# A change to a kernel

A Trainium2 kernel in raw Bass for eight cores. Each change is traced through the code before it is run; then its result is given, and at the end why.

## The reference

~~~python
import numpy as np
import jax
import jax.numpy as jnp
def _softmax(x, axis=-1):
    return jax.nn.softmax(x, axis=axis)
def _gelu(x):
    return jax.nn.gelu(x, approximate=True)
def _silu(x):
    return jax.nn.silu(x)
def _sigmoid(x):
    return jax.nn.sigmoid(x)
def _layernorm(x, axis=-1, eps=1e-5):
    m = jnp.mean(x, axis=axis, keepdims=True)
    v = jnp.var(x, axis=axis, keepdims=True)
    return (x - m) / jnp.sqrt(v + eps)
def _scatter_add(tgt, idx, src, axis=0):
    return tgt.at[idx].add(src)
def _segment_sum(src, seg, n):
    return jax.ops.segment_sum(src, seg, n)
kernel_name = 'mk_recurrent_d1_jaxref_2048_9c1908'
def setup_inputs(seed: int = 0):
    np.random.seed(seed)
    _w = jnp.asarray
    def _L0_attn_setup():
        import jax, jax.numpy as jnp
        import numpy as np
        B, T, FEATS, HEAD = (2, 2048, 2048, 16)
        DIM_HEAD = FEATS // HEAD
        EPS = float(jnp.finfo(jnp.float32).eps)
        def _rms_norm(u, g):
            return u * jax.lax.rsqrt(jnp.mean(u * u, axis=-1, keepdims=True) + EPS) * g
        key = jax.random.key(seed)
        kx, kw = jax.random.split(key)
        x = jax.random.normal(kx, (B, T, FEATS), dtype=jnp.float32)
        W = jax.random.normal(kw, (FEATS, FEATS), dtype=jnp.float32) / np.sqrt(FEATS)
        g1 = jnp.ones((DIM_HEAD,), dtype=jnp.float32)
        g2 = jnp.ones((DIM_HEAD,), dtype=jnp.float32)
        g3 = jnp.ones((DIM_HEAD,), dtype=jnp.float32)
        return {'x': x, 'W': W, 'g1': g1, 'g2': g2, 'g3': g3}
    _L0_attn_in = _L0_attn_setup()
    def _L0_ffn_setup():
        import jax, jax.numpy as jnp
        import numpy as np
        HIDDEN = 2048
        INTER = 8192
        B, S = (4, 1024)
        def _qmatmul(x, w_int8, scale):
            y = jnp.einsum('bsh,ho->bso', x, w_int8.astype(x.dtype))
            return y * scale
        key = jax.random.key(seed)
        ks = jax.random.split(key, 7)
        x = jax.random.normal(ks[0], (B, S, HIDDEN), dtype=jnp.float32)
        w_gate = jax.random.randint(ks[1], (HIDDEN, INTER), -128, 128, dtype=jnp.int32).astype(jnp.int8)
        w_up = jax.random.randint(ks[2], (HIDDEN, INTER), -128, 128, dtype=jnp.int32).astype(jnp.int8)
        w_down = jax.random.randint(ks[3], (INTER, HIDDEN), -128, 128, dtype=jnp.int32).astype(jnp.int8)
        s_gate = jax.random.uniform(ks[4], (INTER,), dtype=jnp.float32) * 0.02 + 0.001
        s_up = jax.random.uniform(ks[5], (INTER,), dtype=jnp.float32) * 0.02 + 0.001
        s_down = jax.random.uniform(ks[6], (HIDDEN,), dtype=jnp.float32) * 0.02 + 0.001
        return {'x': x, 'w_gate': w_gate, 'w_up': w_up, 'w_down': w_down, 's_gate': s_gate, 's_up': s_up, 's_down': s_down}
    _L0_ffn_in = _L0_ffn_setup()
    _d = {
        "L0_attn_x": _L0_attn_in["x"],
        "L0_attn_W": _L0_attn_in["W"],
        "L0_attn_g1": _L0_attn_in["g1"],
        "L0_attn_g2": _L0_attn_in["g2"],
        "L0_attn_g3": _L0_attn_in["g3"],
        "L0_ffn_w_gate": _L0_ffn_in["w_gate"],
        "L0_ffn_w_up": _L0_ffn_in["w_up"],
        "L0_ffn_w_down": _L0_ffn_in["w_down"],
        "L0_ffn_s_gate": _L0_ffn_in["s_gate"],
        "L0_ffn_s_up": _L0_ffn_in["s_up"],
        "L0_ffn_s_down": _L0_ffn_in["s_down"],
    }
    _x0 = _d["L0_attn_x"]
    _d["L0_attn_x"] = jax.random.normal(jax.random.fold_in(jax.random.key(seed), 1), (4, 2048, 2048), dtype=_x0.dtype)
    del _x0
    return _d
def reference(L0_attn_x, L0_attn_W, L0_attn_g1, L0_attn_g2, L0_attn_g3, L0_ffn_w_gate, L0_ffn_w_up, L0_ffn_w_down, L0_ffn_s_gate, L0_ffn_s_up, L0_ffn_s_down):
    def _L0_attn_ref(x, W, g1, g2, g3):
        import jax, jax.numpy as jnp
        import numpy as np
        B, T, FEATS, HEAD = (2, 2048, 2048, 16)
        DIM_HEAD = FEATS // HEAD
        EPS = float(jnp.finfo(jnp.float32).eps)
        def _rms_norm(u, g):
            return u * jax.lax.rsqrt(jnp.mean(u * u, axis=-1, keepdims=True) + EPS) * g
        Bb, Tt, C = x.shape
        sqrt_d = jnp.asarray(DIM_HEAD ** 0.5, dtype=x.dtype)
        w = (x @ W.T).reshape(Bb, Tt, HEAD, DIM_HEAD).transpose(0, 2, 1, 3)
        q = _rms_norm(w, g1)
        k = _rms_norm(w, g2)
        v = _rms_norm(w, g3)
        att = jnp.einsum('bhid,bhjd->bhij', q, k) / sqrt_d
        score = jax.nn.softmax(att, axis=-1) + jax.nn.softmax(att, axis=-2)
        y = jnp.einsum('bhij,bhjd->bihd', score, v).reshape(Bb, Tt, C)
        return y @ W
    def _L0_ffn_ref(x, w_gate, w_up, w_down, s_gate, s_up, s_down):
        import jax, jax.numpy as jnp
        import numpy as np
        HIDDEN = 2048
        INTER = 8192
        B, S = (4, 1024)
        def _qmatmul(x, w_int8, scale):
            y = jnp.einsum('bsh,ho->bso', x, w_int8.astype(x.dtype))
            return y * scale
        gate = jax.nn.silu(_qmatmul(x, w_gate, s_gate))
        up = _qmatmul(x, w_up, s_up)
        fuse = gate * up
        return _qmatmul(fuse, w_down, s_down)
    x = L0_attn_x
    xn = _layernorm(x, axis=-1)
    s = _L0_attn_ref(xn, L0_attn_W, L0_attn_g1, L0_attn_g2, L0_attn_g3)
    g = _silu(_L0_ffn_ref(xn, L0_ffn_w_gate, L0_ffn_w_up, L0_ffn_w_down, L0_ffn_s_gate, L0_ffn_s_up, L0_ffn_s_down))
    x = x + s * g
    return x
~~~

## The kernel

This version passes the check below. Parts that the changes do not touch are left out, as marked.

~~~python
import numpy as np
import ml_dtypes
import concourse.bass as bass
import concourse.mybir as mybir
from concourse.bass_utils import run_bass_kernel_spmd
from contextlib import ExitStack
F32 = mybir.dt.float32
BF16 = mybir.dt.bfloat16
I8 = mybir.dt.int8
AF = mybir.ActivationFunctionType
AX = mybir.AxisListType
ALU = mybir.AluOpType
KB = 1024
NTB = 16
NH = 16
NT = 2048
NC = 2048
ITOT = 8192
SEMAPHORES = (
    "ident_in", "small_in", "consts_set", "gq_set",
    "x_in0", "x_in1", "x_in2",
    "ln_part", "ln_mean", "ln_set", "ln_rstd", "xn_set", "xn_turned", "xnT_set",
# ... lines 23 to 30 stand in the diff
)
def build():
    nc = bass.Bass("TRN2", target_bir_lowering=False)
    x_in = nc.dram_tensor("x_in", [NT, NC], F32, kind="ExternalInput")
    wt_in = nc.dram_tensor("wt_in", [NC, NC], F32, kind="ExternalInput")
    ws_in = nc.dram_tensor("ws_in", [NC, NC], F32, kind="ExternalInput")
    g1_in = nc.dram_tensor("g1_in", [128, 1], F32, kind="ExternalInput")
    g2_in = nc.dram_tensor("g2_in", [128, 1], F32, kind="ExternalInput")
    g3_in = nc.dram_tensor("g3_in", [128, 1], F32, kind="ExternalInput")
    wgu_in = nc.dram_tensor("wgu_in", [64, 128, 2, 16, 128], I8, kind="ExternalInput")
# ... lines 41 to 45 left out
    out_hbm = nc.dram_tensor("out", [1024, NC], F32, kind="ExternalOutput")
    f_dram = nc.dram_tensor("f_dram", [NH, 1024], F32, kind="Internal")
    s_dram = nc.dram_tensor("s_dram", [1024, NC], BF16, kind="Internal")
    base = (nc.sbuf_base + 31) & ~31
    def sb(name, shape, dtype, off):
        return nc.alloc_sbuf_tensor_at(name, shape, dtype, offset=base + off)
    xnT_lo = sb("xnT_lo", [128, 16, 1024], BF16, 0)
# ... lines 53 to 62 stand in the diff
    dsc = [sb(f"dsc{i}", [128, 512], F32, 20 * KB + i * 2 * KB) for i in range(2)]
    dsl = [sb(f"dsl{i}", [128, 512], F32, 24 * KB + i * 2 * KB) for i in range(2)]
    outs_t = [sb(f"outs_t{i}", [128, 512], F32, 28 * KB + i * 2 * KB) for i in range(2)]
    x_t = [sb(f"x_t{i}", [128, 2048], F32, o)
           for i, o in enumerate((160 * KB, 168 * KB, 192 * KB))]
    xn_t = [sb(f"xn_t{i}", [128, 2048], BF16, 176 * KB + i * 4 * KB) for i in range(2)]
# ... lines 69 to 80 stand in the diff
    gv = sb("gv", [128, 4], F32, sml + 64)
    ln_part = [sb(f"ln_part{i}", [128, 4, 6], F32, sml + 640 + 128 * i) for i in range(2)]
    ln_mv = [sb(f"ln_mv{i}", [128, 2], F32, sml + 96 + 32 * i) for i in range(2)]
    ln_sb = [sb(f"ln_sb{i}", [128, 2], F32, sml + 160 + 448 * i) for i in range(2)]
# ... lines 85 to 91 stand in the diff
    rmsS = [sb(f"rmsS{i}", [128, 4], F32, sml + 896 + 32 * i) for i in range(2)]
    rsv = [sb(f"rsv{i}", [128, 8], F32, sml + 960 + 32 * i) for i in range(2)]
    sgv = sb("sgv", [128, 64], F32, sml + 1024)
# ... lines 95 to 100 stand in the diff
        sem = {n: ctx.enter_context(nc.semaphore(n)) for n in SEMAPHORES}
        x_ld = [sem["x_in0"], sem["x_in1"], sem["x_in2"]]
        wt_ld = [ctx.enter_context(nc.semaphore(f"wt_in{i}")) for i in range(8)]
        ws_ld = [ctx.enter_context(nc.semaphore(f"ws_in{i}")) for i in range(16)]
        wgu_ld = [ctx.enter_context(nc.semaphore(f"wgu_in{i}")) for i in range(4)]
        wd_ld = [ctx.enter_context(nc.semaphore(f"wd_in{i}")) for i in range(8)]
# ... lines 107 to 123 left out
        SLOTS = 24
        def row_block(row):
            return (row + 8) % 16
        def slot_of(s):
            if s < 16:
                return 8 + s // 2, 8 * (s % 2)
# ... lines 130 to 141 stand in the diff
            def turn_xn(tb, grp):
                t.wait_ge(sem["xn_set"], tb + 1)
                if 4 * tb + grp >= 2:
                    t.wait_ge(sem["xnT_set"], 4 * tb + grp - 1)
                bank = 6 + grp % 2
                for kk in range(4):
                    k = grp * 4 + kk
                    mm = t.matmul(
                        PS[:, bank * 512 + kk * 128: bank * 512 + (kk + 1) * 128],
                        xn_t[tb % 2][:, 128 * k:128 * (k + 1)], ident[:, :],
                        start=True, stop=True)
                mm.then_inc(sem["xn_turned"], 1)
            for tb in range(4):
                for grp in range(4):
                    turn_xn(tb, grp)
            for i, (tb, q) in enumerate(UNITS):
# ... lines 158 to 160 left out
                pofs = unit_bank(i)
                for k in range(16):
                    if tb == 0 and k % 8 == 0:
                        t.wait_ge(wt_ld[2 * q + k // 8], 16)
                    lhsT = (xnT_lo[:, k, 128 * tb:128 * (tb + 1)] if tb < 8
                            else xnT_t[tb % 2][:, k, :])
                    mm = t.matmul(PS[:, pofs:pofs + 512], lhsT,
                                  whT[:, k, 512 * q:512 * (q + 1)],
                                  start=(k == 0), stop=(k == 15))
                mm.then_inc(sem["w_done"], 1)
# ... lines 171 to 201 stand in the diff
                    if h == 0 and s == 17:
                        t.wait_ge(sem["rn_set"], 64)
                    if SLOTS * h + s >= 2:
                        t.wait_ge(sem["exp_done"], SLOTS * h + s - 1)
                    rb, first = slot_of(s)
                    for n in range(2):
                        mm = t.matmul(
                            PS[:, 1024 * (s % 2) + 512 * n:1024 * (s % 2) + 512 * (n + 1)],
                            rnTq[h % 2][:, rb, :],
                            rnT[h % 2][:, first + 4 * n:first + 4 * (n + 1), :],
                            start=True, stop=True)
# ... lines 213 to 219 stand in the diff
                                              E[:, e_slot(h, row), 128 * jb:128 * (jb + 1)],
                                              ones_c[:, :], start=(row == 0), stop=(row == 7))
# ... lines 222 to 231 stand in the diff
                    t.wait_ge(sem["s_staged"], tb - 1)
                for fc in range(16):
                    if tb == 0:
                        t.wait_ge(ws_ld[fc], 32)
                        if fc == 15:
                            t.wait_ge(sem["y_set"], NH)
                    lhsT = rn[:, fc, 128 * tb:128 * (tb + 1)]
                    for n in range(4):
                        mm = t.matmul(
                            PS[:, pofs + 512 * n:pofs + 512 * (n + 1)],
# ... lines 242 to 259 stand in the diff
                             start=(k == 0), stop=(k == 15))
                for k in range(16):
                    mm = t.matmul(PS[:, pg + 512:pg + 1024], w[:, 1, k, :],
                                  xnT_lo[:, k, 512 * half:512 * (half + 1)],
                                  start=(k == 0), stop=(k == 15))
                mm.then_inc(sem["gu_done"], 1)
            for oc in range(4):
                for q in range(12):
                    grp = 16 * oc + q
# ... lines 269 to 280 stand in the diff
                            mm.then_inc(sem["dn_group"], 1)
                for rt in range(8):
                    for q in range(12, 16):
                        grp = 16 * oc + q
# ... lines 285 to 294 stand in the diff
                            mm.then_inc(sem["dn_done"], 1)
                        elif rt == 7:
                            mm.then_inc(sem["dn_group"], 1)
        @block.vector
        def dve(v):
            def gains():
                v.wait_ge(sem["small_in"], 112)
                v.tensor_mul(gv[:, 2:3], gv[:, 0:1], gv[:, 1:2]).then_inc(sem["gq_set"], 1)
                v.wait_ge(sem["gq_set"], 1)
                v.tensor_scalar_mul(gv[:, 2:3], gv[:, 2:3], 0.08838834764831843).then_inc(sem["gq_set"], 1)
# ... lines 305 to 307 left out
                v.wait_ge(sem["shift_max"], 2)
                v.tensor_tensor(gr1[:, :], gr1[:, :], gr2[:, :], ALU.max).then_inc(sem["shift_max"], 1)
                v.wait_ge(sem["shift_max"], 3)
                v.reduce_max(shift[:, 0:1], gr1[:, :], axis=AX.X).then_inc(sem["shift_max"], 1)
                v.wait_ge(sem["shift_max"], 4)
                v.tensor_scalar(shift[:, 0:1], shift[:, 0:1], -(128.0 ** 0.5), 64.0,
# ... lines 314 to 319 stand in the diff
                    v.bn_stats(ln_part[tb % 2][:, c, :],
                               x_t[tb % 3][:, 512 * c:512 * (c + 1)]).then_inc(sem["ln_part"], 1)
                v.wait_ge(sem["ln_part"], 4 * tb + 4)
                if tb >= 2:
                    v.wait_ge(sem["xn_set"], tb - 1)
                v.bn_aggr(ln_mv[tb % 2][:, :], ln_part[tb % 2][:, :, :]).then_inc(sem["ln_mean"], 1)
# ... lines 326 to 328 left out
            def sums(i):
                v.wait_ge(sem["w_sq"], i + 1)
                v.reduce_sum(rmsS[i % 2][:, :],
                             bass.AP(w_sq[i % 2], 0, [[512, 128], [128, 4], [1, 128]]),
                             axis=AX.X).then_inc(sem["w_red"], 1)
            def norm(i):
                tb, q = UNITS[i]
                v.wait_ge(sem["w_rs"], 2 * i + 2)
                v.tensor_tensor(
                    bass.AP(rn, 4 * q * 2048 + tb * 128, [[32768, 128], [2048, 4], [1, 128]]),
                    bass.AP(PS, unit_bank(i), [[4096, 128], [128, 4], [1, 128]]),
                    bass.AP(rsv[i % 2], 0, [[8, 128], [1, 4], [0, 128]]),
                    ALU.mult).then_inc(sem["rn_set"], 1)
# ... lines 342 to 345 left out
                sums(i)
                if i >= 1:
                    norm(i - 1)
                if i % 4 == 3 and 7 <= i < 55:
                    stats((i - 7) // 4 + 4)
            def turned_and_scaled(h):
# ... lines 352 to 415 stand in the diff
            def scale_bank(i):
                oc, rt = divmod(i, 8)
                v.wait_ge(sem["dn_done"], i + 1)
                if i >= 2:
                    v.wait_ge(sem["dn_out"], i - 1)
                v.tensor_tensor(dsc[i % 2][:, :], PS[:, 512 * rt:512 * (rt + 1)],
                                sd_bc[:, 512 * oc:512 * (oc + 1)],
                                ALU.mult).then_inc(sem["dn_scaled"], 1)
            def gate_and_add(i):
                v.wait_ge(sem["dn_silu"], i + 1)
                v.wait_ge(sb_ld[i % 4], 16 * (i // 4 + 1))
                v.tensor_tensor(dsc[i % 2][:, :], dsl[i % 2][:, :], s_sb[i % 4][:, :],
                                ALU.mult).then_inc(sem["dn_gated"], 1)
# ... lines 429 to 432 left out
                v.tensor_tensor(outs_t[i % 2][:, :], dsc[i % 2][:, :], xr_t[i % 4][:, :],
                                ALU.add).then_inc(sem["dn_out"], 1)
            for oc in range(4):
                scale_bank(8 * oc)
                for rt in range(8):
                    if rt < 7:
                        scale_bank(8 * oc + rt + 1)
                    gate_and_add(8 * oc + rt)
        @block.scalar
        def act(s):
            s.dma_start(out=ident[:, :], in_=id_in.ap()).then_inc(sem["ident_in"], 16)
            s.dma_start(out=gv[:, 0:1], in_=g1_in.ap()).then_inc(sem["small_in"], 16)
            s.dma_start(out=gv[:, 1:2], in_=g2_in.ap()).then_inc(sem["small_in"], 16)
            s.dma_start(out=gv[:, 3:4], in_=g3_in.ap()).then_inc(sem["small_in"], 16)
            s.dma_start(out=gr1[:, :], in_=bass.AP(g1_in, 0, [[0, 128], [1, 128]])).then_inc(sem["small_in"], 16)
            s.dma_start(out=gr2[:, :], in_=bass.AP(g2_in, 0, [[0, 128], [1, 128]])).then_inc(sem["small_in"], 16)
            s.dma_start(out=sgv[:, :], in_=sg_in.ap()).then_inc(sem["small_in"], 16)
            s.dma_start(out=suv[:, :], in_=su_in.ap()).then_inc(sem["small_in"], 16)
            s.wait_ge(sem["consts_set"], 3)
            def normalize(tb):
                mv, sc = ln_mv[tb % 2], ln_sb[tb % 2]
                s.wait_ge(sem["ln_set"], tb + 1)
                s.activation(sc[:, 0:1], mv[:, 1:2], AF.Ln, bias=eps[:, 0:1],
                             scale=1.0).then_inc(sem["ln_rstd"], 1)
                s.wait_ge(sem["ln_rstd"], 3 * tb + 1)
                s.activation(sc[:, 0:1], sc[:, 0:1], AF.Exp, bias=0.0,
                             scale=-0.5).then_inc(sem["ln_rstd"], 1)
                s.wait_ge(sem["ln_rstd"], 3 * tb + 2)
                s.activation(sc[:, 1:2], mv[:, 0:1], AF.Identity, bias=0.0,
                             scale=sc[:, 0:1]).then_inc(sem["ln_rstd"], 1)
# ... lines 463 to 465 left out
                s.activation(xn_t[tb % 2][:, :], x_t[tb % 3][:, :], AF.Identity,
                             bias=sc[:, 1:2], scale=sc[:, 0:1]).then_inc(sem["xn_set"], 1)
            def root(i):
# ... lines 469 to 471 left out
                s.activation(rsv[i % 2][:, 0:4], rmsS[i % 2][:, :], AF.Ln, bias=eps[:, 1:2],
                             scale=1.0).then_inc(sem["w_rs"], 1)
                s.wait_ge(sem["w_rs"], 2 * i + 1)
                s.activation(rsv[i % 2][:, 0:4], rsv[i % 2][:, 0:4], AF.Exp, bias=0.0,
                             scale=-0.5).then_inc(sem["w_rs"], 1)
            def copy_xnT(tb, grp):
                bank = 6 + grp % 2
                s.wait_ge(sem["xn_turned"], 4 * tb + grp + 1)
                dst = (xnT_lo[:, 4 * grp:4 * (grp + 1), 128 * tb:128 * (tb + 1)] if tb < 8
                       else xnT_t[tb % 2][:, 4 * grp:4 * (grp + 1), :])
                s.copy(dst, PS[:, bank * 512:(bank + 1) * 512]).then_inc(sem["xnT_set"], 1)
            for tb in range(4):
                normalize(tb)
                for grp in range(4):
                    copy_xnT(tb, grp)
            for i in range(64):
                pofs = unit_bank(i)
# ... lines 489 to 491 left out
                s.activation(w_sq[i % 2][:, :], PS[:, pofs:pofs + 512], AF.Square,
                             bias=0.0, scale=128.0 ** -0.5).then_inc(sem["w_sq"], 1)
                for tile, grp in turned_behind(i):
                    copy_xnT(tile, grp)
                if i >= 1:
                    root(i - 1)
                if i % 4 == 1 and 9 <= i < 57:
# ... lines 499 to 521 stand in the diff
                s.wait_ge(sem["dn_scaled"], i + 1)
                if i >= 2:
                    s.wait_ge(sem["dn_gated"], i - 1)
                s.activation(dsl[i % 2][:, :], dsc[i % 2][:, :], AF.Silu,
                             bias=0.0, scale=1.0).then_inc(sem["dn_silu"], 1)
        @block.sync
        def sp_queue(y):
# ... lines 529 to 535 left out
            y.wait_ge(sem["rn_set"], 59)
            y.wait_ge(sem["xn_set"], NTB)
            def turn(h):
                y.dma_start_transpose(
                    out=rnT[h % 2][:, :, :], in_=rn[:, h, :]).then_inc(rnT_ld[h % 2], 16)
            turn(0)
# ... lines 542 to 552 stand in the diff
                if h + 1 < NH:
                    if h >= 1:
                        y.wait_ge(sem["att_done"], SLOTS * h)
                    turn(h + 1)
            for tb in range(8):
                y.wait_ge(sem["s_staged"], tb + 1)
                y.dma_start(out=s_dram[128 * tb:128 * (tb + 1), :],
# ... lines 560 to 566 stand in the diff
                oc, rt = divmod(i, 8)
                y.dma_start(out=xr_t[i % 4][:, :],
                            in_=x_in[128 * rt:128 * (rt + 1),
                                     512 * oc:512 * (oc + 1)]).then_inc(xr_ld[i % 4], 16)
                y.dma_start(out=s_sb[i % 4][:, :],
                            in_=s_dram[128 * rt:128 * (rt + 1),
# ... lines 573 to 575 left out
            for i in range(32):
                oc, rt = divmod(i, 8)
                y.wait_ge(sem["dn_out"], i + 1)
                y.dma_start(out=out_hbm[128 * rt:128 * (rt + 1), 512 * oc:512 * (oc + 1)],
# ... lines 580 to 585 left out
        def pool(g):
# ... lines 587 to 590 left out
            for i in range(8):
                q, kh = divmod(i, 2)
                if i >= 3:
                    g.wait_ge(wt_ld[i - 3], 16)
                g.dma_start(out=whT[:, 8 * kh:8 * kh + 8, 512 * q:512 * (q + 1)],
                            in_=wt_in[1024 * kh:1024 * (kh + 1),
# ... lines 597 to 626 stand in the diff
                    if seen % 16 == 0:
                        g.wait_ge(sem["dn_done"], seen // 2)
                    g.wait_ge(wd_ld[grp % 8], 16 * (grp // 8))
                g.dma_start(out=wdb[grp % 8][:, :, :],
                            in_=wd_in[grp, :, :, :]).then_inc(wd_ld[grp % 8], 16)
    return nc
# ... lines 633 to 637 left out
def kernel(L0_attn_x, L0_attn_W, L0_attn_g1, L0_attn_g2, L0_attn_g3,
# ... lines 639 to 652 left out
    wgu = np.ascontiguousarray(
# ... lines 654 to 656 left out
    sgv = np.ascontiguousarray(sg.reshape(64, 128).T)
    suv = np.ascontiguousarray(su.reshape(64, 128).T)
    ident = np.eye(128).astype(ml_dtypes.bfloat16)
    common = {
        "wt_in": wt, "ws_in": W, "g1_in": g1, "g2_in": g2, "g3_in": g3,
        "wgu_in": wgu, "wd_in": wd4, "sg_in": sgv, "su_in": suv,
# ... lines 663 to 679 left out
~~~

## The check

Each version is built for the chip and then run in the instruction-level simulator with its race detector on. The run must end, and the outputs must be finite and agree with the reference within bounds. A version can fail by a data race, a semaphore race, a deadlock, NaN or inf, wrong values, a read of memory that it has not written, or a refusal by the build. The simulator fills memory that was never written with NaN and refuses most reads of bytes that still belong to an earlier tile.

## Change 1, to the kernel above

~~~diff
--- before.py
+++ after.py
@@ -23,8 +23,8 @@
     "w_done", "w_sq", "w_red", "w_rs", "rn_set",
     "shift_max", "shift_set",
     "rnT_in0", "rnT_in1", "rnTq_set", "att_done", "exp_done",
-    "cs_done", "cs_copied", "s_all", "rs_set", "f_out", "f_in", "vv1_set",
-    "y1_done", "y1s_set", "y2_done", "y_set",
+    "cs_done", "cs_copied", "s_all", "rs_set", "f_out", "f_in", "z_set", "y_done", "y_set",
+    "early_gate", "early_up", "early_exp", "early_inv", "early_gated", "early_fused",
     "s_done", "s_staged", "s_out0", "s_out1",
     "sd_in", "gu_done", "silu_set", "fuse_set",
     "dn_group", "dn_done", "dn_scaled", "dn_silu", "dn_gated", "dn_out",
@@ -53,10 +53,13 @@
     rn = sb("rn", [128, 16, 2048], BF16, 32 * KB)
     whT = sb("whT", [128, 16, 2048], BF16, 96 * KB)
     E = sb("E", [128, 24, 1024], BF16, 96 * KB)
-    fuse = sb("fuse", [128, 64, 1024], BF16, 32 * KB)
-    wgu = [sb(f"wgu{i}", [128, 2, 16, 128], BF16, 168 * KB + i * 8 * KB) for i in range(4)]
-    wdb = [sb(f"wdb{i}", [128, 4, 512], BF16, 168 * KB + i * 4 * KB) for i in range(8)]
-    silu_t = [sb(f"silu_t{i}", [128, 512], F32, 160 * KB + 2 * KB * i) for i in range(2)]
+    fuse_a = sb("fuse_a", [128, 4, 1024], BF16, 192 * KB)
+    fuse_b = sb("fuse_b", [128, 2, 1024], BF16, 203 * KB)
+    fuse_c = sb("fuse_c", [128, 4, 1024], BF16, 152 * KB)
+    fuse_d = sb("fuse_d", [128, 54, 1024], BF16, 32 * KB)
+    wgu = [sb(f"wgu{i}", [128, 2, 16, 128], BF16, 160 * KB + i * 8 * KB) for i in range(4)]
+    wdb = [sb(f"wdb{i}", [128, 4, 512], BF16, 160 * KB + i * 4 * KB) for i in range(8)]
+    silu_t = [sb(f"silu_t{i}", [128, 512], F32, 140 * KB + 2 * KB * i) for i in range(2)]
     sd_bc = sb("sd_bc", [128, 2048], F32, 0)
     xr_t = [sb(f"xr_t{i}", [128, 512], F32, 8 * KB + i * 2 * KB) for i in range(4)]
     s_sb = [sb(f"s_sb{i}", [128, 512], BF16, 16 * KB + i * KB) for i in range(4)]
@@ -69,12 +72,11 @@
     xnT_t = [sb(f"xnT_t{i}", [128, 16, 128], BF16, 184 * KB + i * 4 * KB) for i in range(2)]
     rnT = [sb(f"rnT{i}", [128, 16, 128], BF16, 160 * KB + i * 4 * KB) for i in range(2)]
     rnTq = [sb(f"rnTq{i}", [128, 16, 128], BF16, 168 * KB + i * 4 * KB) for i in range(2)]
-    vv1 = sb("vv1", [128, 16, 128], BF16, 144 * KB)
-    escr = sb("escr", [128, 1024], BF16, 148 * KB)
-    f_bc = sb("f_bc", [128, 1024], F32, 152 * KB)
-    y1s = sb("y1s", [128, 1024], F32, 156 * KB)
+    f_bc = sb("f_bc", [128, 1024], F32, 144 * KB)
+    early_e = sb("early_e", [128, 512], F32, 148 * KB)
+    early_g = sb("early_g", [128, 512], F32, 150 * KB)
     ws = [sb(f"ws{i}", [128, 2048], BF16, o * KB) for i, o in enumerate(
-        (176, 180, 184, 188, 192, 196, 203, 160, 164))]
+        (160, 164, 168, 172, 128, 132, 136, 140))]
     w_sq = [sb(f"w_sq{i}", [128, 512], F32, 203 * KB + i * 2 * KB) for i in range(2)]
     s_stage = [sb(f"s_stage{i}", [128, 2048], BF16, 96 * KB + i * 4 * KB) for i in range(2)]
     sml = 200 * KB
@@ -85,7 +87,7 @@
     S1 = [sb(f"S1_{i}", [128, 16], F32, sml + 192 + 64 * i) for i in range(2)]
     S2 = [sb(f"S2_{i}", [128, 16], F32, sml + 320 + 64 * i) for i in range(2)]
     Sc = sb("Sc", [128, 16], F32, sml + 448)
-    rS = sb("rS", [128, 16], F32, sml + 512)
+    rS = [sb(f"rS{i}", [128, 16], F32, sml + o) for i, o in enumerate((512, 2880))]
     shift = sb("shift", [128, 2], F32, sml + 576)
     ones_c = sb("ones_c", [128, 1], BF16, sml)
     eps = sb("eps", [128, 2], F32, sml + 32)
@@ -95,6 +97,7 @@
     suv = sb("suv", [128, 64], F32, sml + 1280)
     ident = sb("ident", [128, 128], BF16, sml + 1536)
     gr1 = sb("gr1", [128, 128], F32, sml + 1792)
+    nsg = sb("nsg", [128, 16], F32, sml + 2816)
     gr2 = sb("gr2", [128, 128], F32, sml + 2304)
     with ExitStack() as ctx:
         PS = ctx.enter_context(nc.psum_tensor("PS", [128, 4096], F32))
@@ -130,12 +133,29 @@
             return s - 16, 0
         def e_slot(h, row):
             return (16 * h + row) % 24
-        def y_before(s):
-            return 3 * s - 2 * min(max(s - 17, 0), 4)
+        LATE_ROWS = 5
+        EARLY = 20
+        LATE_Y = (0,) * 5 + (2,) * 5 + (0,) * 14
+        MAIN_Y = (0,) * 14 + (3, 3, 3, 1, 1, 1, 1, 3, 3, 3)
+        FILL = (3,) * 5 + (1,) * 5 + (3,) * 4 + (0,) * 10
+        def wgu_place(blk):
+            return 2 + blk % 2 if blk < 10 else (blk - 8) % 4
+        def wgu_loads(blk):
+            return sum(wgu_place(b) == wgu_place(blk) for b in range(blk + 1))
+        def fuse_at(blk):
+            if blk < 4:
+                return fuse_a[:, blk, :]
+            if blk < 6:
+                return fuse_b[:, blk - 4, :]
+            if blk < 10:
+                return fuse_c[:, blk - 6, :]
+            return fuse_d[:, blk - 10, :]
+        def early_bank(u):
+            return 512 * (4, 0, 2, 4, 0)[u - 15] if u >= 15 else 2048
         def ws_half(fc, half):
-            if 7 <= fc < 14:
-                return rn[:, 2 * (fc - 7) + half, 1024:2048]
-            return ws[fc if fc < 7 else fc - 7][:, 1024 * half:1024 * (half + 1)]
+            if fc < 7 or fc == 15:
+                return rn[:, 2 * min(fc, 7) + half, 1024:2048]
+            return ws[fc - 7][:, 1024 * half:1024 * (half + 1)]
         @block.tensor
         def pe(t):
             t.wait_ge(sem["ident_in"], 16)
@@ -171,31 +191,40 @@
                 for tile, grp in turned_behind(i):
                     turn_xn(tile, grp)
             def y_matmul(h, m):
-                row, n = divmod(m % 32, 2)
+                row, n = divmod(m, 2)
+                if n == 0:
+                    t.wait_ge(sem["z_set"], 16 * h + row + 1)
+                if m == 0 and h >= 1:
+                    t.wait_ge(sem["y_set"], h)
+                mm = t.matmul(PS[:, 3072 + 512 * n:3584 + 512 * n],
+                              rn[:, h, 128 * row_block(row):128 * (row_block(row) + 1)],
+                              E[:, e_slot(h, row), 512 * n:512 * (n + 1)],
+                              start=(row == 0), stop=(row == 15))
+                if m == 31:
+                    mm.then_inc(sem["y_done"], 1)
+            def early_matmul(u, m):
+                blk, half = divmod(u, 2)
+                up, k = divmod(m, 16)
+                pofs = early_bank(u) + 512 * up
                 if m == 0:
-                    t.wait_ge(sem["cs_copied"], h + 1)
-                    if h == NH - 1:
-                        t.wait_ge(sem["exp_done"], SLOTS * NH)
-                if m == 32:
-                    t.wait_ge(sem["vv1_set"], h + 1)
-                    if h >= 1:
-                        t.wait_ge(sem["y_set"], h)
-                Eh = E[:, e_slot(h, row), 512 * n:512 * (n + 1)]
-                if m < 32:
-                    mm = t.matmul(PS[:, 2048 + 512 * n:2560 + 512 * n],
-                                  rn[:, h, 128 * row_block(row):128 * (row_block(row) + 1)], Eh,
-                                  start=(row == 0), stop=(row == 15))
-                    if m == 31:
-                        mm.then_inc(sem["y1_done"], 1)
-                else:
-                    mm = t.matmul(PS[:, 3072 + 512 * n:3584 + 512 * n],
-                                  vv1[:, row_block(row), :], Eh,
-                                  start=(row == 0), stop=(row == 15))
-                    if m == 63:
-                        mm.then_inc(sem["y2_done"], 1)
+                    t.wait_ge(wgu_ld[wgu_place(blk)], 16 * wgu_loads(blk))
+                    if u <= 15:
+                        t.wait_ge(sem["cs_copied"], u + 1)
+                    if u >= 1:
+                        t.wait_ge(sem["early_gated"], u if u <= 15 else u - 2)
+                elif m == 16 and u >= 1:
+                    t.wait_ge(sem["early_fused"], u if u <= 15 else u - 2)
+                mm = t.matmul(PS[:, pofs:pofs + 512], wgu[wgu_place(blk)][:, up, k, :],
+                              xnT_lo[:, k, 512 * half:512 * (half + 1)],
+                              start=(k == 0), stop=(k == 15))
+                if m == 15:
+                    mm.then_inc(sem["early_gate"], 1)
+                elif m == 31:
+                    mm.then_inc(sem["early_up"], 1)
             t.wait_ge(sem["consts_set"], 3)
             for h in range(NH):
                 t.wait_ge(sem["rnTq_set"], h + 1)
+                late, main, fill = 2 * (16 - LATE_ROWS), 0, 0
                 for s in range(SLOTS):
                     if h == 0 and s < 2:
                         t.wait_ge(sem["rn_set"], 60 + 2 * s)
@@ -213,7 +242,7 @@
                     mm.then_inc(sem["att_done"], 1)
                     if 17 <= s <= 20:
                         if s == 17 and h >= 1:
-                            t.wait_ge(sem["y1s_set"], h)
+                            t.wait_ge(sem["early_gated"], h)
                         for jb in range(2 * (s - 17), 2 * (s - 16)):
                             for row in range(8):
                                 mm = t.matmul(PS[:, 2048 + jb:2049 + jb],
@@ -222,10 +251,33 @@
                         if s == 20:
                             mm.then_inc(sem["cs_done"], 1)
                     if h >= 1:
-                        for m in range(y_before(s), y_before(s + 1)):
+                        for m in range(fill, fill + FILL[s]):
+                            early_matmul(h - 1, m)
+                        fill += FILL[s]
+                    if h >= 2:
+                        for m in range(late, late + LATE_Y[s]):
+                            y_matmul(h - 2, m)
+                        late += LATE_Y[s]
+                    if h >= 1:
+                        for m in range(main, main + MAIN_Y[s]):
                             y_matmul(h - 1, m)
-            for m in range(64):
+                        main += MAIN_Y[s]
+            t.wait_ge(sem["exp_done"], SLOTS * NH)
+            for m in range(32):
+                early_matmul(15, m)
+            for m in range(2 * (16 - LATE_ROWS), 32):
+                y_matmul(NH - 2, m)
+            for u in (16, 17):
+                for m in range(32):
+                    early_matmul(u, m)
+            for u in (18, 19):
+                for m in range(8 * (u - 18), 8 * (u - 17)):
+                    y_matmul(NH - 1, m)
+                for m in range(32):
+                    early_matmul(u, m)
+            for m in range(16, 32):
                 y_matmul(NH - 1, m)
+            t.wait_ge(sem["early_fused"], EARLY)
             for tb in range(8):
                 pofs = (tb % 2) * 2048
                 if tb >= 2:
@@ -242,18 +294,18 @@
                             lhsT, ws_half(fc, n // 2)[:, 512 * (n % 2):512 * (n % 2 + 1)],
                             start=(fc == 0), stop=(fc == 15))
                 mm.then_inc(sem["s_done"], 1)
-            for u in range(128):
+            for u in range(EARLY, 128):
                 blk, half = divmod(u, 2)
                 pg = (u % 4) * 1024
-                w = wgu[blk % 4]
+                w = wgu[wgu_place(blk)]
                 if half == 0:
-                    t.wait_ge(wgu_ld[blk % 4], 16 * (blk // 4 + 1))
-                if u == 0:
+                    t.wait_ge(wgu_ld[wgu_place(blk)], 16 * wgu_loads(blk))
+                if u == EARLY:
                     t.wait_ge(sem["s_staged"], 7)
-                elif u == 2:
+                elif u == EARLY + 2:
                     t.wait_ge(sem["s_staged"], 8)
-                elif u >= 4:
-                    t.wait_ge(sem["fuse_set"], u - 3)
+                elif u >= EARLY + 4:
+                    t.wait_ge(sem["fuse_set"], u - EARLY - 3)
                 for k in range(16):
                     t.matmul(PS[:, pg:pg + 512], w[:, 0, k, :],
                              xnT_lo[:, k, 512 * half:512 * (half + 1)],
@@ -269,12 +321,12 @@
                     t.wait_ge(wd_ld[grp % 8], 16 * (grp // 8 + 1))
                     for rt in range(8):
                         if grp == 0:
-                            t.wait_ge(sem["fuse_set"], 125 + rt // 2)
+                            t.wait_ge(sem["fuse_set"], 125 - EARLY + rt // 2)
                         elif q == 0:
                             t.wait_ge(sem["dn_scaled"], 8 * (oc - 1) + rt + 1)
                         for u in range(4):
                             mm = t.matmul(PS[:, 512 * rt:512 * (rt + 1)],
-                                          fuse[:, 4 * q + u, 128 * rt:128 * (rt + 1)],
+                                          fuse_at(4 * q + u)[:, 128 * rt:128 * (rt + 1)],
                                           wdb[grp % 8][:, u, :],
                                           start=(q == 0 and u == 0), stop=False)
                         if rt == 7:
@@ -285,10 +337,10 @@
                         if rt == 0:
                             t.wait_ge(wd_ld[grp % 8], 16 * (grp // 8 + 1))
                             if grp == 15:
-                                t.wait_ge(sem["fuse_set"], 128)
+                                t.wait_ge(sem["fuse_set"], 128 - EARLY)
                         for u in range(4):
                             mm = t.matmul(PS[:, 512 * rt:512 * (rt + 1)],
-                                          fuse[:, 4 * q + u, 128 * rt:128 * (rt + 1)],
+                                          fuse_at(4 * q + u)[:, 128 * rt:128 * (rt + 1)],
                                           wdb[grp % 8][:, u, :],
                                           start=False, stop=(q == 15 and u == 3))
                         if q == 15:
@@ -314,6 +366,7 @@
                                 ALU.mult, ALU.add).then_inc(sem["shift_set"], 1)
                 v.wait_ge(sem["shift_set"], 1)
                 v.tensor_scalar_min(shift[:, 1:2], shift[:, 0:1], 0.0).then_inc(sem["shift_set"], 1)
+                v.tensor_scalar_mul(nsg[:, :], sgv[:, 0:16], -1.0).then_inc(sem["gq_set"], 1)
             def stats(tb):
                 v.wait_ge(x_ld[tb % 3], 16 * (tb // 3 + 1))
                 for c in range(4):
@@ -352,64 +405,106 @@
                 v.wait_ge(rnT_ld[h % 2], 16 * (h // 2 + 1))
                 v.tensor_scalar_mul(rnTq[h % 2][:, :, :], rnT[h % 2][:, :, :],
                                     gv[:, 2:3]).then_inc(sem["rnTq_set"], 1)
-            def sums_and_values(h):
+            def row_sums(h):
                 v.wait_ge(sem["exp_done"], SLOTS * (h + 1))
                 v.wait_ge(sem["cs_copied"], h + 1)
                 v.tensor_add(Sc[:, :], S1[h % 2][:, :], S2[h % 2][:, :]).then_inc(sem["s_all"], 1)
                 v.wait_ge(sem["s_all"], h + 1)
-                if h >= 1:
-                    v.wait_ge(sem["f_out"], 16 * h)
-                v.reciprocal(rS[:, :], Sc[:, :]).then_inc(sem["rs_set"], 1)
-                v.wait_ge(sem["rs_set"], h + 1)
-                v.tensor_tensor(vv1[:, :, :],
-                                bass.AP(rn, h * 2048, [[32768, 128], [128, 16], [1, 128]]),
-                                bass.AP(rS, 0, [[16, 128], [1, 16], [0, 128]]),
-                                ALU.mult).then_inc(sem["vv1_set"], 1)
-            def row_part(h):
-                v.wait_ge(sem["f_in"], 16 * (h + 1))
-                v.wait_ge(sem["y1_done"], h + 1)
+                v.reciprocal(rS[h % 2][:, :], Sc[:, :]).then_inc(sem["rs_set"], 1)
+            def scale_row(h, row):
+                if row == 0:
+                    v.wait_ge(sem["f_in"], 16 * (h + 1))
+                    v.wait_ge(sem["rs_set"], h + 1)
+                rb = row_block(row)
                 v.scalar_tensor_tensor(
-                    bass.AP(y1s, 0, [[1024, 128], [128, 8], [1, 128]]),
-                    bass.AP(PS, 2048, [[4096, 128], [128, 8], [1, 128]]), gv[:, 3:4],
-                    bass.AP(f_bc, 0, [[1024, 128], [1, 8], [8, 128]]),
-                    ALU.mult, ALU.mult).then_inc(sem["y1s_set"], 1)
-            def column_part(h):
-                v.wait_ge(sem["y1s_set"], h + 1)
-                v.wait_ge(sem["y2_done"], h + 1)
+                    E[:, e_slot(h, row), :], f_bc[:, :], rS[h % 2][:, rb:rb + 1],
+                    E[:, e_slot(h, row), :], ALU.add, ALU.mult).then_inc(sem["z_set"], 1)
+            def result(h):
+                v.wait_ge(sem["y_done"], h + 1)
+                v.tensor_scalar_mul(rn[:, h, 0:1024], PS[:, 3072:4096],
+                                    gv[:, 3:4]).then_inc(sem["y_set"], 1)
+            def early_gate(u):
+                blk, pofs = u // 2, early_bank(u)
+                v.wait_ge(sem["early_exp"], u + 1)
+                v.tensor_scalar(early_e[:, :], early_e[:, :], 1e30, 1.0,
+                                ALU.min, ALU.add).then_inc(sem["early_inv"], 1)
+                v.wait_ge(sem["early_inv"], 2 * u + 1)
+                v.reciprocal(early_e[:, :], early_e[:, :]).then_inc(sem["early_inv"], 1)
+                v.wait_ge(sem["early_inv"], 2 * u + 2)
                 v.scalar_tensor_tensor(
-                    rn[:, h, 0:1024], PS[:, 3072:4096], gv[:, 3:4], y1s[:, :],
-                    ALU.mult, ALU.add).then_inc(sem["y_set"], 1)
+                    early_g[:, :], PS[:, pofs:pofs + 512], sgv[:, blk:blk + 1], early_e[:, :],
+                    ALU.mult, ALU.mult).then_inc(sem["early_gated"], 1)
+            def early_product(u):
+                blk, half = divmod(u, 2)
+                pofs = early_bank(u) + 512
+                v.wait_ge(sem["early_gated"], u + 1)
+                v.wait_ge(sem["early_up"], u + 1)
+                v.scalar_tensor_tensor(
+                    fuse_at(blk)[:, 512 * half:512 * (half + 1)], PS[:, pofs:pofs + 512],
+                    suv[:, blk:blk + 1], early_g[:, :],
+                    ALU.mult, ALU.mult).then_inc(sem["early_fused"], 1)
             turned_and_scaled(0)
             norm(63)
-            for h in range(NH + 1):
+            for h in range(NH):
                 if h >= 1:
-                    sums_and_values(h - 1)
-                    row_part(h - 1)
-                if h < NH:
-                    v.wait_ge(sem["cs_done"], h + 1)
-                    v.tensor_copy(S2[h % 2][:, 0:8], PS[:, 2048:2056]).then_inc(sem["cs_copied"], 1)
+                    row_sums(h - 1)
+                if h >= 2:
+                    for row in range(16 - LATE_ROWS, 16):
+                        scale_row(h - 2, row)
+                if h >= 1:
+                    early_gate(h - 1)
+                    scale_row(h - 1, 0)
+                if h >= 2:
+                    result(h - 2)
+                if h >= 1:
+                    for row in range(1, 4):
+                        scale_row(h - 1, row)
+                    early_product(h - 1)
+                    for row in range(4, 7):
+                        scale_row(h - 1, row)
                 if h + 1 < NH:
                     if h >= 1:
                         v.wait_ge(sem["att_done"], SLOTS * h)
                     turned_and_scaled(h + 1)
                 if h >= 1:
-                    column_part(h - 1)
+                    for row in range(7, 10):
+                        scale_row(h - 1, row)
+                v.wait_ge(sem["cs_done"], h + 1)
+                v.tensor_copy(S2[h % 2][:, 0:8], PS[:, 2048:2056]).then_inc(sem["cs_copied"], 1)
+                if h >= 1:
+                    scale_row(h - 1, 10)
+            row_sums(NH - 1)
+            for row in range(16 - LATE_ROWS, 16):
+                scale_row(NH - 2, row)
+            early_gate(15)
+            early_product(15)
+            result(NH - 2)
+            early_gate(16)
+            for row in range(4):
+                scale_row(NH - 1, row)
+            early_product(16)
+            for u in (17, 18, 19):
+                early_gate(u)
+                early_product(u)
+                for row in range(4 * (u - 16), 4 * (u - 15)):
+                    scale_row(NH - 1, row)
+            result(NH - 1)
             for tb in range(8):
                 v.wait_ge(sem["s_done"], tb + 1)
                 if tb >= 2:
                     v.wait_ge(s_st[tb % 2], 16 * (tb // 2))
                 v.tensor_copy(s_stage[tb % 2][:, :],
                               PS[:, (tb % 2) * 2048:(tb % 2) * 2048 + 2048]).then_inc(sem["s_staged"], 1)
-            for u in range(128):
+            for u in range(EARLY, 128):
                 blk, half = divmod(u, 2)
                 pu = (u % 4) * 1024 + 512
-                v.wait_ge(sem["gu_done"], u + 1)
-                v.wait_ge(sem["silu_set"], u + 1)
-                if u == 64:
+                v.wait_ge(sem["gu_done"], u - EARLY + 1)
+                v.wait_ge(sem["silu_set"], u - EARLY + 1)
+                if u == 84:
                     v.wait_ge(s_st[0], 64)
                     v.wait_ge(s_st[1], 64)
                 v.scalar_tensor_tensor(
-                    fuse[:, blk, 512 * half:512 * (half + 1)], PS[:, pu:pu + 512],
+                    fuse_at(blk)[:, 512 * half:512 * (half + 1)], PS[:, pu:pu + 512],
                     suv[:, blk:blk + 1], silu_t[u % 2][:, :],
                     ALU.mult, ALU.mult).then_inc(sem["fuse_set"], 1)
             v.wait_ge(sem["sd_in"], 16)
@@ -499,23 +594,35 @@
                     normalize((i - 9) // 4 + 4)
             root(63)
             s.wait_ge(sem["shift_set"], 2)
+            s.wait_ge(sem["gq_set"], 3)
+            def early_exp(u):
+                blk, pofs = u // 2, early_bank(u)
+                s.wait_ge(sem["early_gate"], u + 1)
+                if u >= 1:
+                    s.wait_ge(sem["early_gated"], u)
+                s.activation(early_e[:, :], PS[:, pofs:pofs + 512], AF.Exp, bias=0.0,
+                             scale=nsg[:, blk:blk + 1]).then_inc(sem["early_exp"], 1)
             for h in range(NH):
                 for sl in range(SLOTS):
                     rb, first = slot_of(sl)
+                    scores = PS[:, 1024 * (sl % 2):1024 * (sl % 2 + 1)]
                     s.wait_ge(sem["att_done"], SLOTS * h + sl + 1)
                     if first:
-                        dst, total = escr[:, :], S2[h % 2][:, rb:rb + 1]
+                        dst, total = scores, S2[h % 2][:, rb:rb + 1]
                     else:
                         dst, total = E[:, e_slot(h, (rb + 8) % 16), :], S1[h % 2][:, rb:rb + 1]
-                    s.activation(dst, PS[:, 1024 * (sl % 2):1024 * (sl % 2 + 1)], AF.Exp,
-                                 bias=shift[:, 1:2], scale=1.0,
+                    s.activation(dst, scores, AF.Exp, bias=shift[:, 1:2], scale=1.0,
                                  accum_out=total).then_inc(sem["exp_done"], 1)
-            for u in range(128):
-                blk = u // 2
+                    if h >= 1 and sl == 7:
+                        early_exp(h - 1)
+            for u in range(15, EARLY):
+                early_exp(u)
+            for u in range(EARLY, 128):
+                blk, i = u // 2, u - EARLY
                 pg = (u % 4) * 1024
-                s.wait_ge(sem["gu_done"], u + 1)
-                if u >= 2:
-                    s.wait_ge(sem["fuse_set"], u - 1)
+                s.wait_ge(sem["gu_done"], i + 1)
+                if i >= 2:
+                    s.wait_ge(sem["fuse_set"], i - 1)
                 s.activation(silu_t[u % 2][:, :], PS[:, pg:pg + 512], AF.Silu,
                              bias=0.0, scale=sgv[:, blk:blk + 1]).then_inc(sem["silu_set"], 1)
             for i in range(32):
@@ -542,11 +649,12 @@
             for h in range(NH + 1):
                 if h >= 1:
                     y.wait_ge(sem["rs_set"], h)
-                    y.dma_start(out=bass.AP(f_dram, 1024 * (h - 1), [[8, 128], [1, 8]]),
-                                in_=rS[:, 0:8]).then_inc(sem["f_out"], 16)
+                    y.dma_start(out=bass.AP(f_dram, 1024 * (h - 1), [[1, 128], [128, 8]]),
+                                in_=rS[(h - 1) % 2][:, 0:8],
+                                allow_slow_non_contiguous=True).then_inc(sem["f_out"], 16)
                     y.wait_ge(sem["f_out"], 16 * h)
                     if h >= 2:
-                        y.wait_ge(sem["y1s_set"], h - 1)
+                        y.wait_ge(sem["z_set"], 16 * (h - 1))
                     y.dma_start(out=f_bc[:, :],
                                 in_=bass.AP(f_dram, 1024 * (h - 1),
                                             [[0, 128], [1, 1024]])).then_inc(sem["f_in"], 16)
@@ -560,7 +668,7 @@
                             in_=s_stage[tb % 2][:, :]).then_inc(s_st[tb % 2], 16)
             y.wait_ge(s_st[0], 64)
             y.wait_ge(s_st[1], 64)
-            y.wait_ge(sem["gu_done"], 128)
+            y.wait_ge(sem["gu_done"], 128 - EARLY)
             y.dma_start(out=sd_bc[:, :],
                         in_=bass.AP(sd_in, 0, [[0, 128], [1, 2048]])).then_inc(sem["sd_in"], 16)
             def load_x_and_s(i):
@@ -597,30 +705,45 @@
                                       512 * q:512 * (q + 1)].rearrange(
                                 "(k p) c -> p k c", k=8)).then_inc(wt_ld[i], 16)
             g.wait_ge(sem["att_done"], 1)
-            for fc in range(16):
-                if fc >= 14:
-                    g.wait_ge(sem["att_done"], SLOTS * (fc + 1))
-                elif fc == 13:
-                    g.wait_ge(sem["y_set"], 14)
-                elif fc >= 1:
-                    g.wait_ge(sem["y_set"], fc)
+            def load_wgu(blk):
+                if blk >= 2:
+                    g.wait_ge(wgu_ld[wgu_place(blk)], 16 * (wgu_loads(blk) - 1))
+                g.dma_start(out=wgu[wgu_place(blk)][:, :, :, :],
+                            in_=wgu_in[blk, :, :, :, :]).then_inc(wgu_ld[wgu_place(blk)], 16)
+            def load_ws(fc):
                 for half in range(2):
                     g.dma_start(out=ws_half(fc, half),
                                 in_=ws_in[128 * fc:128 * (fc + 1),
                                           1024 * half:1024 * (half + 1)]).then_inc(ws_ld[fc], 16)
-            for blk in range(64):
-                if blk == 0:
-                    g.wait_ge(sem["y_set"], NH)
-                elif blk == 1:
-                    g.wait_ge(sem["s_done"], 8)
-                if blk >= 4:
-                    g.wait_ge(sem["gu_done"], 2 * (blk - 3))
-                    g.wait_ge(wgu_ld[blk % 4], 16 * (blk // 4))
-                g.dma_start(out=wgu[blk % 4][:, :, :, :],
-                            in_=wgu_in[blk, :, :, :, :]).then_inc(wgu_ld[blk % 4], 16)
+            load_wgu(0)
+            load_wgu(1)
+            for i in range(7):
+                g.wait_ge(sem["early_up"], 2 * i + 2)
+                load_wgu(i + 2)
+                g.wait_ge(sem["y_set"], 2 * i + 2)
+                load_ws(i)
+            g.wait_ge(sem["att_done"], SLOTS * NH)
+            for fc in range(7, 11):
+                load_ws(fc)
+            g.wait_ge(sem["early_up"], 16)
+            load_wgu(9)
+            g.wait_ge(sem["y_done"], NH - 1)
+            for fc in range(11, 15):
+                load_ws(fc)
+            g.wait_ge(sem["early_up"], 18)
+            load_wgu(10)
+            g.wait_ge(sem["early_up"], EARLY)
+            load_wgu(11)
+            g.wait_ge(sem["y_done"], NH)
+            load_ws(15)
+            g.wait_ge(sem["s_done"], 8)
+            for blk in range(12, 64):
+                if blk >= 14:
+                    g.wait_ge(sem["gu_done"], 2 * (blk - 13))
+                load_wgu(blk)
             for grp in range(64):
                 if grp < 8:
-                    g.wait_ge(sem["gu_done"], 2 * (61 + grp // 2))
+                    g.wait_ge(sem["gu_done"], 2 * (51 + grp // 2))
                 else:
                     seen = grp - 7
                     g.wait_ge(sem["dn_group"], seen - seen // 16)
~~~

### Trace

1. The diff in order.
   - Semaphores: the `vv1`/`y1`/`y2` names go; `z_set`, `y_done` and the `early_*` names come.
   - SBUF: `fuse` splits in four; `wgu`, `wdb` move to 160 KB, `silu_t` to 140; `f_bc` 144, `early_e` 148, `early_g` 150; `ws` and `rS` change, `nsg` is new.
   - Helpers: `LATE_Y`, `MAIN_Y`, `FILL`, `wgu_place`, `fuse_at`, `early_bank`, `ws_half`.
   - PE: one y product per head; early gate/up units 0..19; later loops start at `EARLY`.
   - DVE: `row_sums`, `scale_row`, `result`, early gating.
   - ACT: `early_exp`; the exps of odd slots below 16 write back into `scores`.
   - SP: new `f_dram` layout. Pool: new load order.

2. Bytes. `E` takes 96–144 KB, `fuse_c` 152–160, `rnT`/`rnTq` 160–176, wgu places 2 and 3 176–192, `fuse_a` 192–200, `fuse_b` 203–207. `nsg` ends at sml+2880 and `rS[1]` at sml+2944, under 3072. `fuse_d` covers 32–140 KB, meeting `silu_t` at its end only. Its block 42 reaches `s_stage` at 96 KB, and u=84 is exactly blk 42, where the `s_st` waits stand.

3. Does ACT overwrite an E row still needed? Head h row r reuses head h-2 row r+8 for r<8, and head h-1 row r-8 otherwise. Late y starts at m=22, row 11, and puts rows 11..15 behind scores s=5..9. Their overwrites are at s=6, 8, 10, 12, 14. Main puts m 0..2 at s=14, 3..5 at 15, 6..8 at 16, then 9, 10, 11, 12, and 13..15 at s=21. Row 4 needs m=9 (s=17) and is overwritten at s=20; row 6 needs m=13 (s=21) and is overwritten at s=22; row 7 needs m=15 and goes at s=23. Each exp waits `att_done` of its own score, issued after those products; the Trainium skill's TensorE page says matmuls complete in program order. The tightest case, row 11 at s=5 against s=6, closes this way.

4. Are z values ready and counted in order? DVE iteration h issues rows 11..15 of h-2, then rows 0..10 of h-1, so `16 * h + row + 1` matches one engine's sequence. `scale_row` changes E only after `row_sums`, which waits for all exps and `cs_copied`, so column sums saw unscaled E.

5. Does the f_bc handshake cycle? SP for head h-1 waits `rs_set` h, then `z_set` 16(h-1). Both come from DVE before `scale_row(h-1, 0)` waits `f_in` 16h. With one `f_bc`, the z wait covers the old readers. The removed `f_out` wait is covered: `rS` alternates, and scaling head h-2 already waited for the `f_in` following its `f_out`. `S1`/`S2` reuse follows `rnTq_set`, issued after the earlier `row_sums`.

6. Does DVE iteration h block PE? Gate m=15 falls at s=5 and signals `early_gate`; ACT takes it after sl=7. PE at s=9 needs exps through index 7, already issued. Late y ends at s=9, releasing `result(h-2)`; main m=0 at s=14 waits `y_set` h-1. Column sums at s=17 wait `early_gated` h. `cs_done` at s=20 needs main only through m=11, hence row 5, issued earlier. Row 10 follows the copy, and its products are at s=23. No cycle results.

7. PSUM. Units 0..15 put gate in bank 4 and up in bank 5. Bank 4 passes from `cs_copied` to gate, then `early_gated` back to column sums. Bank 5 is protected by `early_fused`. Tail gate banks are 4, 0, 2, 4, 0 for u=15..19. u=18 waits gated and fused 16, covering u=15; u=19 waits 17, covering u=16. `exp_done` 384 frees the score banks. y uses banks 6 and 7, and its next start waits `y_set`. The s phase waits `early_fused` 20, and bank 4..7 users at tb=1 follow the fc=15 wait on `y_set` 16.

8. Wgu. Loop i reloads the place of block i after `early_up` 2i+2. Block 9 waits 16 (block 7), block 10 waits 18 (block 8), block 11 waits 20 (block 9). Block 12 uses `ws` bytes after `s_done` 8. Block 14 waits `gu_done` 2, block 10. `wgu_loads` counts each place separately. `wdb` group 0 waits `gu_done` 102: through u=121, block 60, the last in place 0.

9. Ws. fc<7 writes the upper halves of rn heads 2i and 2i+1 after `y_set` 2i+2. fc 7..10 replace rnT/rnTq after all scores. fc 11..14 replace E slots 16..23 after `y_done` 15; head 15 has slots 0..15. fc=15 waits `y_done` 16 before heads 14 and 15. Pool's waits on `y_set` 14 and `early_up` 16 are met without a later Pool load.

10. Arithmetic. DRAM index is `128*b + p`, natural token order, so `(f_bc[i] + rS[j]) * E` gives both softmax weights, and `gv[:, 3:4]` applies g3. `nsg` is third on `gq_set`, awaited by ACT. Mixed SBUF inputs and one PSUM input per DVE instruction are legal; ACT's PSUM write is fp32.

11. Is exp finite? xn has unit variance and int8 weights about 74 deviation, so a raw gate has about 3344. Times s_gate up to 0.021, negative values beyond -88.7 are common, so `early_e` gets +inf. The next line applies `ALU.min` with 1e30, adds 1, and takes the reciprocal. The product is about -350 × 1e-30, effectively SiLU's zero. Infinity is overwritten before multiplication, and no inf×0 forms. Whether a transient inf alone stops the run is not settled by the printed check, which asks for finite outputs.

12. Tail counts. `fuse_set` totals 108; u=24 waits 1, and down waits 105..108. DVE runs early units 15..19 between z rows in groups of four, before PE asks for each group. SP's last `f_in` needs `z_set` 240, given before it.

13. The forecast is a pass. The riskiest new access is the in-place E reuse, closed by the score's `att_done` after late and main y products. The remaining doubt is step 11's temporary infinity, clamped by `1e30`; the `allow_slow_non_contiguous` keyword is also not explained by the printed lines.

Verdict before the run: it passes the check (chance of passing: 60 in 100).

### Result

The version produced NaN or inf.

~~~text
NonfiniteError: dt.float32@PS_set+2048:[[4096, 128], [1, 512]]_acted has 1697 nonfinite elements, 2.58941650390625%
~~~

## Trying a fix

Step 11 found it: `early_exp` reads 512 columns at `PS` offset 2048, bank 4, and 1697 of its 65536 results (2.589%) are nonfinite before `ALU.min` acts. A repair needs a bounded ACT result; tanh gives the same sigmoid without an extra handshake.

~~~diff
--- before.py
+++ after.py
@@ -367,5 +367,5 @@
                 v.wait_ge(sem["shift_set"], 1)
                 v.tensor_scalar_min(shift[:, 1:2], shift[:, 0:1], 0.0).then_inc(sem["shift_set"], 1)
-                v.tensor_scalar_mul(nsg[:, :], sgv[:, 0:16], -1.0).then_inc(sem["gq_set"], 1)
+                v.tensor_scalar_mul(nsg[:, :], sgv[:, 0:16], 0.5).then_inc(sem["gq_set"], 1)
             def stats(tb):
                 v.wait_ge(x_ld[tb % 3], 16 * (tb // 3 + 1))
@@ -427,9 +427,7 @@
                 blk, pofs = u // 2, early_bank(u)
                 v.wait_ge(sem["early_exp"], u + 1)
-                v.tensor_scalar(early_e[:, :], early_e[:, :], 1e30, 1.0,
-                                ALU.min, ALU.add).then_inc(sem["early_inv"], 1)
-                v.wait_ge(sem["early_inv"], 2 * u + 1)
-                v.reciprocal(early_e[:, :], early_e[:, :]).then_inc(sem["early_inv"], 1)
-                v.wait_ge(sem["early_inv"], 2 * u + 2)
+                v.tensor_scalar(early_e[:, :], early_e[:, :], 0.5, 0.5,
+                                ALU.mult, ALU.add).then_inc(sem["early_inv"], 1)
+                v.wait_ge(sem["early_inv"], u + 1)
                 v.scalar_tensor_tensor(
                     early_g[:, :], PS[:, pofs:pofs + 512], sgv[:, blk:blk + 1], early_e[:, :],
@@ -601,5 +599,5 @@
                 if u >= 1:
                     s.wait_ge(sem["early_gated"], u)
-                s.activation(early_e[:, :], PS[:, pofs:pofs + 512], AF.Exp, bias=0.0,
+                s.activation(early_e[:, :], PS[:, pofs:pofs + 512], AF.Tanh, bias=0.0,
                              scale=nsg[:, blk:blk + 1]).then_inc(sem["early_exp"], 1)
             for h in range(NH):
~~~

With scale 0.5 times `s_gate`, tanh stays within -1 and 1, and `0.5 * t + 0.5` is exactly the sigmoid that the product needs. `early_inv` now rises once per unit, so its wait is `u + 1`; all cross-engine waits stay as they were. The Trainium skill's page on activation LUTs puts tanh in `exp_and_others`. The remaining risk is a race or a wrong value that the early stop hid. Chance of passing: 80 in 100.

The patched version passed the check.

The run confirms that tanh in place of the Exp removes the nonfinite result and that the outputs stay within bounds; the patched version was not run on a chip. It cures the fault and adds no wait. "is exactly the sigmoid" holds only in real arithmetic: for a strongly negative gate fp32 tanh rounds to -1 and the factor is 0. That relative accuracy is given up; clamping the scaled gate before the Exp would keep more.

## Why change 1 failed

The deciding rule is the check's: it lists "NaN or inf" as a failure of its own, and the result shows that this covers an instruction's intermediate output. Before the change, all 128 gate units went through `AF.Silu`, with no Exp of the gate, and the attention Exps had `bias=shift[:, 1:2]`.

On a chip the old arithmetic looks harmless (not run): min turns +inf into 1e30, the reciprocal gives about 1e-30, and the product is nearly zero, as SiLU is there.

The trace in hindsight. Step 11 went wrong at its end. It had the place and the arithmetic, then set the finding aside because the check "asks for finite outputs". The printed check also says that a version fails by "NaN or inf", a line that step 11 passed over.

Step 13 then ranked the doubt below E reuse, although the overflow is all but certain on these inputs and is met on any schedule. The deciding counts that hold on recount are in steps 3 and 8: late y starts at m=22, block 14 waits `gu_done` 2 for block 10, and `wdb` group 0 waits 102. The patched version keeps them all and passes. The `allow_slow_non_contiguous` doubt of step 13 did not stop the build, since the first run already reached the Exp.

To carry over. Where a change builds SiLU from Exp, bound the Exp input using the actual scales, or use a bounded function such as tanh, because this check rejects an infinity in an intermediate result even when the next instruction clamps it.
